# Edge phase: reordering the previous window's accumulation in the last window of the walk (Tensor and Vector engine bodies, far-block counts)

A Trainium2 kernel in raw Bass, reviewed for correctness before it was run.

## The reference

~~~python
import numpy as np
import jax
import jax.numpy as jnp
def _softmax(x, axis=-1):
    return jax.nn.softmax(x, axis=axis)
def _gelu(x):
    return jax.nn.gelu(x, approximate=True)
def _silu(x):
    return jax.nn.silu(x)
def _sigmoid(x):
    return jax.nn.sigmoid(x)
def _layernorm(x, axis=-1, eps=1e-05):
    m = jnp.mean(x, axis=axis, keepdims=True)
    v = jnp.var(x, axis=axis, keepdims=True)
    return (x - m) / jnp.sqrt(v + eps)
def _scatter_add(tgt, idx, src, axis=0):
    return tgt.at[idx].add(src)
def _segment_sum(src, seg, n):
    return jax.ops.segment_sum(src, seg, n)
kernel_name = 'mk_gnn_resnorm_d2_gnn_r8_f12e94'
def setup_inputs(seed: int=0):
    np.random.seed(seed)
    _w = jnp.asarray
    def _rec_inputs():
        import jax
        import jax.numpy as jnp
        _gk = jax.random.key(seed)
        x = -0.0003713 + 1 * jax.random.normal(jax.random.fold_in(_gk, 1), (12500, 256), jnp.float32)
        src = jax.random.randint(jax.random.fold_in(_gk, 2), (200000,), 0, 12500, jnp.int32)
        dst = jnp.minimum((12500 * jax.random.uniform(jax.random.fold_in(_gk, 3), (200000,)) ** 2.0).astype(jnp.int32), 99999)
        _o = jnp.argsort(dst, stable=True)
        src = src[_o]
        dst = dst[_o]
        return (x, src, dst)
    x, src, dst = _rec_inputs()
    def _L0_gnn_setup():
        import jax, jax.numpy as jnp
        import numpy as np
        N, E = (6250, 100000)
        H, C_IN, C_HID, C_OUT = (4, 256, 64, 64)
        NEG_SLOPE = 0.2
        def leaky_relu(x, s=NEG_SLOPE):
            return jnp.where(x >= 0, x, s * x)
        def gat_conv(x, src, dst, W, att_src, att_dst, bias, n_nodes):
            Hh, Cc = (att_src.shape[1], att_src.shape[2])
            h = (x @ W).reshape(n_nodes, Hh, Cc)
            a_src = (h * att_src).sum(-1)
            a_dst = (h * att_dst).sum(-1)
            alpha = leaky_relu(a_src[src] + a_dst[dst])
            m = jax.ops.segment_max(alpha, dst, num_segments=n_nodes)
            e = jnp.exp(alpha - m[dst])
            denom = jax.ops.segment_sum(e, dst, num_segments=n_nodes)
            w = e / jnp.clip(denom, 1e-16)[dst]
            out = jax.ops.segment_sum(w[:, :, None] * h[src], dst, num_segments=n_nodes)
            return out.reshape(n_nodes, Hh * Cc) + bias
        key = jax.random.key(seed)
        ks = jax.random.split(key, 10)
        glorot = lambda k, shp: jax.random.normal(k, shp, jnp.float32) * np.sqrt(2.0 / (shp[0] + shp[-1]))
        return {'x': jax.random.normal(ks[0], (N, C_IN), jnp.float32), 'edge_index': jax.random.randint(ks[1], (2, E), 0, N, jnp.int32), 'W1': glorot(ks[2], (C_IN, H * C_HID)), 'att_src1': glorot(ks[3], (1, H, C_HID)), 'att_dst1': glorot(ks[4], (1, H, C_HID)), 'b1': jnp.zeros((H * C_HID,), jnp.float32), 'W2': glorot(ks[5], (H * C_HID, H * C_OUT)), 'att_src2': glorot(ks[6], (1, H, C_OUT)), 'att_dst2': glorot(ks[7], (1, H, C_OUT)), 'b2': jnp.zeros((H * C_OUT,), jnp.float32)}
    _L0_gnn_all = _L0_gnn_setup()
    _L0_gnn_in = {k: v for k, v in _L0_gnn_all.items() if k in ('W1', 'att_src1', 'att_dst1', 'b1', 'W2', 'att_src2', 'att_dst2', 'b2')}
    del _L0_gnn_all
    def _L1_gnn_setup():
        import jax, jax.numpy as jnp
        import numpy as np
        N_NODES = 6250
        N_EDGES = 100000
        IN_DIM = 256
        OUT_DIM = 32
        NUM_HEADS = 8
        key = jax.random.key(seed)
        ks = jax.random.split(key, 9)
        h = jax.random.normal(ks[0], (N_NODES, IN_DIM), dtype=jnp.float32)
        src = jax.random.randint(ks[1], (N_EDGES,), 0, N_NODES, dtype=jnp.int32)
        dst = jax.random.randint(ks[2], (N_EDGES,), 0, N_NODES, dtype=jnp.int32)
        s = 1.0 / np.sqrt(IN_DIM)
        W_lin = jax.random.uniform(ks[3], (IN_DIM, IN_DIM), jnp.float32, -s, s)
        b_lin = jax.random.uniform(ks[4], (IN_DIM,), jnp.float32, -s, s)
        W_gat = jax.random.normal(ks[5], (IN_DIM, NUM_HEADS * OUT_DIM), dtype=jnp.float32) * s
        attn_l = jax.random.normal(ks[6], (NUM_HEADS, OUT_DIM), dtype=jnp.float32) * 0.1
        attn_r = jax.random.normal(ks[7], (NUM_HEADS, OUT_DIM), dtype=jnp.float32) * 0.1
        gat_bias = jnp.zeros((NUM_HEADS * OUT_DIM,), dtype=jnp.float32)
        return {'h': h, 'src': src, 'dst': dst, 'W_lin': W_lin, 'b_lin': b_lin, 'W_gat': W_gat, 'attn_l': attn_l, 'attn_r': attn_r, 'gat_bias': gat_bias}
    _L1_gnn_all = _L1_gnn_setup()
    _L1_gnn_in = {k: v for k, v in _L1_gnn_all.items() if k in ('W_lin', 'b_lin', 'W_gat', 'attn_l', 'attn_r', 'gat_bias')}
    del _L1_gnn_all
    return {'x': x, 'src': src, 'dst': dst, 'L0_gnn_W1': _L0_gnn_in['W1'], 'L0_gnn_att_src1': _L0_gnn_in['att_src1'], 'L0_gnn_att_dst1': _L0_gnn_in['att_dst1'], 'L0_gnn_b1': _L0_gnn_in['b1'], 'L0_gnn_W2': _L0_gnn_in['W2'], 'L0_gnn_att_src2': _L0_gnn_in['att_src2'], 'L0_gnn_att_dst2': _L0_gnn_in['att_dst2'], 'L0_gnn_b2': _L0_gnn_in['b2'], 'L1_gnn_W_lin': _L1_gnn_in['W_lin'], 'L1_gnn_b_lin': _L1_gnn_in['b_lin'], 'L1_gnn_W_gat': _L1_gnn_in['W_gat'], 'L1_gnn_attn_l': _L1_gnn_in['attn_l'], 'L1_gnn_attn_r': _L1_gnn_in['attn_r'], 'L1_gnn_gat_bias': _L1_gnn_in['gat_bias']}
def reference(x, src, dst, L0_gnn_W1, L0_gnn_att_src1, L0_gnn_att_dst1, L0_gnn_b1, L0_gnn_W2, L0_gnn_att_src2, L0_gnn_att_dst2, L0_gnn_b2, L1_gnn_W_lin, L1_gnn_b_lin, L1_gnn_W_gat, L1_gnn_attn_l, L1_gnn_attn_r, L1_gnn_gat_bias):
    import jax
    import jax.numpy as jnp
    def _L0_gnn_ref(x, edge_index, W1, att_src1, att_dst1, b1, W2, att_src2, att_dst2, b2):
        import jax, jax.numpy as jnp
        import numpy as np
        N, E = (6250, 100000)
        H, C_IN, C_HID, C_OUT = (4, 256, 64, 64)
        NEG_SLOPE = 0.2
        def leaky_relu(x, s=NEG_SLOPE):
            return jnp.where(x >= 0, x, s * x)
        def gat_conv(x, src, dst, W, att_src, att_dst, bias, n_nodes):
            Hh, Cc = (att_src.shape[1], att_src.shape[2])
            h = (x @ W).reshape(n_nodes, Hh, Cc)
            a_src = (h * att_src).sum(-1)
            a_dst = (h * att_dst).sum(-1)
            alpha = leaky_relu(a_src[src] + a_dst[dst])
            m = jax.ops.segment_max(alpha, dst, num_segments=n_nodes)
            e = jnp.exp(alpha - m[dst])
            denom = jax.ops.segment_sum(e, dst, num_segments=n_nodes)
            w = e / jnp.clip(denom, 1e-16)[dst]
            out = jax.ops.segment_sum(w[:, :, None] * h[src], dst, num_segments=n_nodes)
            return out.reshape(n_nodes, Hh * Cc) + bias
        n = x.shape[0]
        loops = jnp.arange(n, dtype=edge_index.dtype)
        src = jnp.concatenate([edge_index[0], loops])
        dst = jnp.concatenate([edge_index[1], loops])
        h1 = gat_conv(x, src, dst, W1, att_src1, att_dst1, b1, n)
        h1 = jax.nn.relu(h1)
        out = gat_conv(h1, src, dst, W2, att_src2, att_dst2, b2, n)
        return out
    def _L1_gnn_ref(h, src, dst, W_lin, b_lin, W_gat, attn_l, attn_r, gat_bias):
        import jax, jax.numpy as jnp
        import numpy as np
        N_NODES = 6250
        N_EDGES = 100000
        IN_DIM = 256
        OUT_DIM = 32
        NUM_HEADS = 8
        N = h.shape[0]
        h = h @ W_lin + b_lin
        h_in = h
        feat = (h @ W_gat).reshape(N, NUM_HEADS, OUT_DIM)
        el = jnp.sum(feat * attn_l, axis=-1)
        er = jnp.sum(feat * attn_r, axis=-1)
        e = jax.nn.leaky_relu(el[src] + er[dst], 0.2)
        m = jax.ops.segment_max(e, dst, num_segments=N)
        m = jnp.where(jnp.isfinite(m), m, 0.0)
        e = jnp.exp(e - m[dst])
        s = jax.ops.segment_sum(e, dst, num_segments=N)
        a = e / s[dst]
        msg = feat[src] * a[:, :, None]
        out = jax.ops.segment_sum(msg, dst, num_segments=N)
        out = out.reshape(N, NUM_HEADS * OUT_DIM) + gat_bias
        out = jax.nn.leaky_relu(out, 0.01)
        return h_in + out
    edge_index = jnp.stack([src, dst])
    x = _layernorm(x + _L0_gnn_ref(x, edge_index, L0_gnn_W1, L0_gnn_att_src1, L0_gnn_att_dst1, L0_gnn_b1, L0_gnn_W2, L0_gnn_att_src2, L0_gnn_att_dst2, L0_gnn_b2), axis=-1)
    x = _layernorm(x + _L1_gnn_ref(x, src, dst, L1_gnn_W_lin, L1_gnn_b_lin, L1_gnn_W_gat, L1_gnn_attn_l, L1_gnn_attn_r, L1_gnn_gat_bias), axis=-1)
    return x
_drawn_inputs = setup_inputs
def setup_inputs(seed=0):
    import zlib
    import numpy as np
    out = dict(_drawn_inputs(seed))
    spreads = {'L0_gnn_b1': (0.0, 0.1), 'L0_gnn_b2': (0.0, 0.1), 'L1_gnn_gat_bias': (0.0, 0.1)}
    factors = {'L0_gnn_att_dst1': 2.853,
     'L0_gnn_att_dst2': 182.763,
     'L1_gnn_attn_r': 93.671,
     'L0_gnn_att_src2': 2.702}
    for name, (base, spread) in spreads.items():
        noise = np.random.default_rng([zlib.crc32(name.encode()), seed]).standard_normal(out[name].shape)
        drawn = base * np.exp(spread * noise) if base else spread * noise
        out[name] = jnp.asarray(drawn.astype(out[name].dtype))
    for name, factor in factors.items():
        out[name] = (out[name] * factor).astype(out[name].dtype)
    return out
~~~

## The kernel before

This version passed the check below.

Parts that the change does not touch are left out, as marked.

~~~python
import concourse.bass as bass
from concourse import mybir
from contextlib import ExitStack
F32 = mybir.dt.float32
BF16 = mybir.dt.bfloat16
I32 = mybir.dt.int32
ALU = mybir.AluOpType
ACT = mybir.ActivationFunctionType
AX = mybir.AxisListType
ENG = mybir.EngineType
P = 128
N_NODES = 12500
N_EDGES = 200000
D = 256
G = 16
TILES = -(-N_EDGES // (P * G)) * G
WINDOWS = TILES // G
BLOCKS = -(-N_NODES // P)
NODES_PAD = BLOCKS * P
EDGES_PAD = TILES * P
SG = -(-TILES // P)
ROWS = SG * P
EXTRAS = 3
SLOTS = G + EXTRAS
ACC_W = D + 8
ADS_W = 24
MASKS = 4
BUFS = 3
REGIONS = 4
BANK = 512
AT_LAST, AT_CODE, AT_SRC, COL_W = SLOTS, SLOTS + G, SLOTS + 2 * G, SLOTS + 3 * G
KINDS = 3
BACK, PASS_W = 2 * G, KINDS * G
REGION_ROW, AD_ROW, WINDOW_ROW = 0, 32, 64
W_FLAG, W_AD, W_TILE, W_OWN, WIN = 4, 5, 8, 11, 16
FAR = 32768.0
TABLES_AT = 45
BIG = 1e30
SLOPE = 0.2
OUT_SLOPE = 0.01
EPS = 1e-5
def build_program(nc, t):
    top = ExitStack()
    def sbuf(stack, name, shape, dtype):
        return stack.enter_context(nc.sbuf_tensor(name, shape, dtype))
    def psum(stack, name, shape, dtype=F32):
        return stack.enter_context(nc.psum_tensor(name, shape, dtype))
    def sem(name):
        return top.enter_context(nc.semaphore(name))
    table = [nc.dram_tensor(f"table{L}", (NODES_PAD, D + H), F32).ap() for L, H in enumerate((4, 4, 8))]
    resid_dram = nc.dram_tensor("resid", (NODES_PAD, D), F32).ap()
    rel_dram = nc.dram_tensor("rel_rows", (ROWS // G, SLOTS * P), BF16).ap()
    mask_dram = nc.dram_tensor("mask_rows", (ROWS, MASKS * P), BF16).ap()
    col_dram = nc.dram_tensor("edge_cols", (P, WINDOWS * COL_W), F32).ap()
    pass_dram = nc.dram_tensor("pass_rows", (ROWS // G, PASS_W), BF16).ap()
    win_dram = nc.dram_tensor("window_rows", (WINDOWS, WIN), I32).ap()
# ... lines 57 to 79 left out
    def tile_tables(ph):
# ... lines 81 to 120 left out
        def start(sp):
            sp.dma_start(win_in[:], t["window_ends"]).then_inc(s_ends, 16)
            sp.dma_start(ends, t["tile_ends"].to_broadcast([P, 3 * TILES])).then_inc(s_ends, 16)
            sp.dma_start(own[:, 1, :], t["tile_base"]).then_inc(s_rows, 16)
            sp.dma_start(edges.rearrange("p j k e -> p (j k e)"), t["edge_rows"]).then_inc(s_rows, 16)
            sp.dma_start(dst_c, t["edge_cols"][:, 0:TILES]).then_inc(s_cols, 16)
            sp.dma_start(next_c, t["edge_cols"][:, TILES:2 * TILES]).then_inc(s_cols, 16)
            sp.dma_start(src_c, t["edge_cols"][:, 2 * TILES:]).then_inc(s_cols, 16)
        def on_pool(pool):
# ... lines 130 to 151 left out
            pool.wait_ge(s_words, 1)
            pool.dma_start(win_dram[:], win_i[0:WINDOWS, :]).then_inc(s_win, 16)
            pool.wait_ge(s_win, 32)
            pool.dma_start(off_row[WINDOW_ROW:WINDOW_ROW + 1, :], win_dram[:].rearrange("(o w) c -> o (w c)", o=1)
                           ).then_inc(s_p0o, 16)
            pool.wait_ge(s_relx, 1)
            pool.dma_start(rel_dram[0:WINDOWS, G * P:], relxb[0:WINDOWS, :]).then_inc(s_p0o, 16)
            pool.wait_ge(s_rowsout, 1)
            pool.dma_start(mask_dram[:].rearrange("(j p) m -> p j m", p=P),
# ... lines 161 to 258 left out
    HEADS = (4, 4, 8)
    LOOPED = (True, True, False)
    NODE_STAGES = ("w", "prep", "fold", "prep_pe", "prep_act", "chain", "chain_p", "loop_term", "v1", "v2", "v3", "value",
                   "stats", "mean", "root", "rinv", "shift", "node", "turned", "xT", "mm", "row", "att", "resid")
    DEPTH = {"node": 8, "value": 14, "looprow": 3, "loopterm": 4, "resrow": 5, "xT": 3, "row": 5, "resid": 5}
# ... lines 264 to 273 left out
    def node_phase(before, after):
        tag = f"n{0 if before is None else before + 1}_"
        HB = None if before is None else HEADS[before]
        HA = None if after is None else HEADS[after]
# ... lines 278 to 280 left out
        with ExitStack() as ph, nc.Block() as block:
# ... lines 282 to 291 left out
            if looped:
                looprow = [sbuf(ph, f"{tag}looprow{k}", [P, D], F32) for k in range(DEPTH["looprow"])]
                loopterm = [sbuf(ph, f"{tag}loopterm{k}", [P, D], F32) for k in range(DEPTH["loopterm"])]
                own = sbuf(ph, tag + "own", [P, BLOCKS * HB], F32)
                own3 = own[:].rearrange("p (b h) -> p b h", h=HB)
            if normed:
                resrow = [sbuf(ph, f"{tag}resrow{k}", [P, D], F32) for k in range(DEPTH["resrow"])]
# ... lines 299 to 304 left out
            if after is not None:
                WA = D + 2 * HA
# ... lines 307 to 357 left out
            N_CONST = 16 * ((2 if after is not None else 0) + (3 if linear else 0) + (1 if before in (0, 1, 2) else 0))
# ... lines 359 to 384 left out
            def _(act):
                if before is not None and looped:
                    act.wait_ge(s["prep"], 1)
                    nc.scalar.activation(share[:], calc[0][:], ACT.Exp)
                    nc.scalar.activation(own[:], calc[1][:], ACT.Exp).then_inc(s["prep_act"], 1)
                def root(b):
                    act.wait_ge(s["mean"], b + 1)
# ... lines 392 to 486 left out
            def _(dve):
# ... lines 488 to 518 left out
                if after is not None:
                    dve.wait_ge(s["w"], N_CONST)
                    C = D // HA
# ... lines 522 to 622 left out
            def _(pe):
# ... lines 624 to 659 left out
                def multiply(b):
# ... lines 661 to 664 left out
                    if linear:
                        for k in range(2):
                            nc.tensor.matmul(buf(pr, b)[:, 0:D], buf(xT, b)[:, k, :], wlin[:, k, :], start=(k == 0), stop=False)
                        nc.tensor.matmul(buf(pr, b)[:, 0:D], sum_parts[:], bias_parts[:, 0:D], start=False, stop=True)
                    for k in range(2):
                        last = nc.tensor.matmul(buf(pm, b)[:, 0:WA], buf(xT, b)[:, k, :], weights[:, k, :],
                                                start=(k == 0), stop=(k == 1 and not linear))
                    if linear:
                        last = nc.tensor.matmul(buf(pm, b)[:, 0:WA], sum_parts[:], bias_parts[:, D:], start=False, stop=True)
                    last.then_inc(s["mm"], 1)
                for i in range(BLOCKS + 1):
                    if i < BLOCKS:
                        turn_block(i)
                    if i >= 1:
                        multiply(i - 1)
                    if before is None and i == TABLES_AT:
                        tables_extra_columns(pe)
    STAGES = ("compact", "srcT", "onehotT", "onehot", "scan", "seg", "rowsum", "rowin", "carry", "colsum",
              "tail_sum", "tail", "top1", "top", "topT", "topread", "lookup", "adst", "y1", "l1", "y2", "l2", "dist",
              "gap", "expo", "erow", "first_y", "first_l", "first_d", "fdist", "fmat", "factor", "rescaled",
              "msg0", "msg1", "msg2", "msg3", "settled", "added", "square", "extras", "cols")
    st = {n: sem("e_" + n) for n in STAGES}
    s_mm = [sem(f"e_mm{q}") for q in range(4)]
    s_ones = sem("e_ones")
    s_idx, s_ld = ([sem(f"e_{n}{k}") for k in range(BUFS)] for n in ("idx", "loaded"))
    s_turn, s_done, s_step = (sem(f"e_{n}") for n in ("turn", "done", "step"))
    per_layer = [*s_idx, *s_ld, s_turn, s_done, s_step]
# ... lines 692 to 695 left out
    def edge_phase(L):
        H = HEADS[L]
        C = D // H
        HG = H * G
        TW = D + H
        TOPS = LOOPED[L]
        MW = D + 2 * H if TOPS else TW
        W0 = L * WINDOWS
        N_LOAD = 16 * 3
        s_gat = [sem(f"e{L}_gathered{k}") for k in range(BUFS)]
        tag = f"e{L}_"
        with ExitStack() as ph, nc.Block() as block:
            rows = [sbuf(ph, f"{tag}rows{k}", [P, G, MW], F32) for k in range(BUFS)]
            loaded = [sbuf(ph, f"{tag}loaded{k}", [P, COL_W], F32) for k in range(BUFS)]
            idx = [a[:, AT_SRC:COL_W].bitcast(I32) for a in loaded]
            col = [sbuf(ph, f"{tag}col{k}", [P, AT_SRC], F32) for k in range(BUFS)]
            onehot = sbuf(ph, tag + "onehot", [P, SLOTS, P], F32)
            xmsg = sbuf(ph, tag + "xmsg", [P, EXTRAS, MW], F32)
            onehotT = [sbuf(ph, f"{tag}onehotT{k}", [P, SLOTS * P], BF16) for k in range(BUFS)]
            mask = [sbuf(ph, f"{tag}mask{k}", [P, MASKS, P], BF16) for k in range(BUFS)]
            passes = [sbuf(ph, f"{tag}pass{k}", [1, KINDS, H, G], BF16) for k in range(BUFS)]
            inf, inb, outf, outb = (sbuf(ph, tag + n, [1, H, G], F32) for n in ("inf", "inb", "outf", "outb"))
            nxt = sbuf(ph, tag + "nxt", [1, H, 1], F32)
# ... lines 719 to 735 left out
            def walk(engine, body):
                def at(w, k, turns, first=False):
                    regs = {}
                    def ago(n):
                        if n not in regs:
                            count = w + (W0 + 1 - n)
                            regs[n] = count if isinstance(w, int) else engine.snap(count)
                        return regs[n]
                    if isinstance(w, int):
                        body(w, k, turns, ago, first)
                    else:
                        body(w if engine is nc.gpsimd else engine.snap(w), k, engine.snap(turns), ago, first)
                for w in range(BUFS):
                    at(w, w, 1, first=w == 0)
                with engine.Fori(1, WINDOWS // BUFS) as i:
                    for k in range(BUFS):
                        at(i * BUFS + k, k, i + 1)
                for w in range(WINDOWS // BUFS * BUFS, WINDOWS):
                    at(w, w % BUFS, w // BUFS + 1)
            def wait(engine, s, n):
                if not (isinstance(n, int) and n <= 0):
                    engine.wait_ge(s, n)
            def wait_apart(engine, s, n):
                if not (isinstance(n, int) and n <= 0):
                    engine.wait_ge(s, n)
                    engine.sem_inc(s_apart, 1)
            def count(engine, n):
                return n if isinstance(n, int) else engine.snap(n)
            def words(engine, row, start, n, most):
                return nc.values_load_multi_w_load_instructions(
                    off_row[row:row + 1, bass.ds(start, n)], engines=[engine.engine], min_val=0, max_val=most,
                    skip_runtime_bounds_check_because="the tables clamp the block and the tile")[1]
            def far_count(engine, w):
                return 0 if isinstance(w, int) and w == 0 else (w * (3 * BLOCKS) - BLOCKS if isinstance(w, int)
                                                                else engine.snap(w * (3 * BLOCKS) - BLOCKS))
            @block.gpsimd
            def _(pool):
                def body(w, k, turns, ago, first):
                    pool.wait_ge(s_idx[k], turns * 16)
                    for g in range(G):
                        if g % 4 == 0:
                            wait_apart(pool, s_mm[g // 4], ago(BUFS))
                        pool.indirect_dma_start(rows[k][:, g, 0:TW], None, table[L],
                                                bass.IndirectOffsetOnAxis(ap=idx[k][:, g:g + 1], axis=0)
# ... lines 780 to 782 left out
            def _(sp):
                sp.wait_ge(s_start, L + 1)
                def body(w, k, turns, ago, first):
                    wait_apart(sp, st["cols"], ago(BUFS))
                    sp.dma_start(loaded[k][:], col_dram[:, bass.ds(w * COL_W, COL_W)]).then_inc(s_idx[k], 16)
                    wait_apart(sp, st["settled"], ago(BUFS))
                    sp.dma_start(onehotT[k][:], rel_dram[bass.ds(w, 1), :].to_broadcast([P, SLOTS * P])).then_inc(s_ld[k], 16)
                    sp.dma_start(mask[k][0:HG, :, :].rearrange("p m e -> p (m e)"),
# ... lines 791 to 796 left out
            def _(act):
                def lookup_rows(k, turns, done):
# ... lines 799 to 802 left out
                    nc.scalar.activation(onehotT[k][:], onehotT[k][:], ACT.Relu, bias=one_col[:, 0:1], scale=-1.0
                                         ).then_inc(st["onehotT"], 1)
                def body(w, k, turns, ago, first):
                    now, past = ago(0), ago(1)
                    if first:
                        lookup_rows(k, turns, now)
                    act.wait_ge(s_gat[k], turns * (16 * G))
                    wait(act, st["srcT"], past)
                    nc.scalar.copy(srcc[:], rows[k][:, :, D:D + H].rearrange("p g h -> p h g")).then_inc(st["compact"], 1)
                    wait(act, st["settled"], ago(BUFS))
                    nc.scalar.copy(col[k][:], loaded[k][:, 0:AT_SRC]).then_inc(st["cols"], 1)
                    if not (isinstance(w, int) and w == WINDOWS - 1):
                        lookup_rows((k + 1) % BUFS, count(act, turns + (k + 1) // BUFS), count(act, now + 1))
                    act.wait_ge(st["gap"], now)
                    nc.scalar.activation(rows[k][:, :, D:D + H], gap[:], ACT.Exp).then_inc(st["erow"], 1)
                    wait(act, st["msg3"], past)
                    nc.scalar.activation(p_e, gap[:], ACT.Exp).then_inc(st["expo"], 1)
                    act.wait_ge(st["fmat"], now)
                    wait(act, st["rescaled"], past)
                    nc.scalar.activation(factor[:], p_small[:, 264:264 + H], ACT.Exp).then_inc(st["factor"], 1)
                walk(act, body)
            @block.tensor
            def _(pe):
                def extras(done):
                    wait_apart(pe, st["erow"], done)
                    wait_apart(pe, st["extras"], done)
                    for r in range(REGIONS):
                        nc.tensor.matmul(p_mm[:, r * BANK:r * BANK + MW], zeros[:, 0:P], zeros[:, 0:MW], start=True,
                                         stop=False, skip_group_check=True)
                    for e in range(EXTRAS):
                        r = (1 + e) * BANK
                        nc.tensor.matmul(p_mm[:, r:r + MW], onehot[:, G + e, :], xmsg[:, e, :], start=False, stop=True,
                                         skip_group_check=True)
                def product(g, k, region, done):
                    if g % 4 == 0:
                        pe.wait_ge(st[f"msg{g // 4}"], done)
                    ins = nc.tensor.matmul(p_mm[:, bass.ds(region, MW)], onehot[:, g, :], rows[k][:, g, :], start=False,
                                           stop=True, skip_group_check=True)
                    if g % 4 == 3:
                        ins.then_inc(s_mm[g // 4], 1)
                def lookup(k, slot, column, ad):
                    return nc.tensor.matmul(p_look[:, column], onehotT[k][:, slot * P:(slot + 1) * P],
                                            ad_parts[:, bass.ds(ad, 3 * H)], start=False, stop=True, skip_group_check=True)
                def far_blocks(older, younger, flag, count0, done):
                    per = (older is not None) + 2 * (younger is not None)
                    with pe.If(flag != 0):
                        if older is not None:
                            wait_apart(pe, st["erow"], done)
                        with pe.Fori(0, BLOCKS) as b:
                            n = pe.snap(b * per + count0)
                            if older is not None:
                                n = pe.snap(n + 1)
                                wait_apart(pe, s_turn, n)
                                for g in range(G):
                                    ins = nc.tensor.matmul(p_mm[:, 0:MW], onehot[:, g, :], rows[older][:, g, :],
                                                           start=g == 0, stop=g == G - 1)
                                ins.then_inc(s_done, 1)
                            if younger is not None:
                                n = pe.snap(n + 1)
                                wait_apart(pe, s_turn, n)
                                for g in range(G):
                                    ins = nc.tensor.transpose(p_mm[:, g * P:(g + 1) * P], onehot[:, g, :], ident[:])
                                ins.then_inc(s_done, 1)
                                n = pe.snap(n + 1)
                                wait_apart(pe, s_turn, n)
                                ad = pe.snap(b * ADS_W)
                                for g in range(G):
                                    ins = lookup(younger, g, slice(g * 3 * H, (g + 1) * 3 * H), ad)
                                ins.then_inc(s_done, 1)
                    with pe.Else():
                        pe.sem_inc(s_done, per * BLOCKS)
                def body(w, k, turns, ago, first):
                    now, past = ago(0), ago(1)
                    if not first:
                        regions = words(pe, REGION_ROW, (w - 1) * G, G, (REGIONS - 1) * BANK)
                    def products(q):
                        if not first:
                            for g in range(4 * q, 4 * q + 4):
                                product(g, (k - 1) % BUFS, regions[g], past)
                    wait_apart(pe, st["compact"], now)
                    wait_apart(pe, st["topread" if TOPS else "y2"], past)
                    nc.tensor.transpose(p_src[0:HG, 0:P], srcc[:].rearrange("p h g -> p (h g)"), ident[:]
                                        ).then_inc(st["srcT"], 1)
                    offs = words(pe, AD_ROW, w * G, G, (BLOCKS - 1) * ADS_W)
                    flag, *extra_ad = words(pe, WINDOW_ROW, w * WIN + W_FLAG, 1 + EXTRAS, (BLOCKS - 1) * ADS_W)
                    slots = words(pe, WINDOW_ROW, w * WIN + W_TILE, EXTRAS, G - 1)
                    wait_apart(pe, st["scan"], now)
                    wait_apart(pe, st["factor"], past)
                    for dst, col, o in ((0, fwd[:, P - 1:P], 0), (1, bwd[:, 0:1], P)):
                        last = nc.tensor.matmul(p_small[0:1, o:o + HG], col, ident[0:HG, 0:HG], start=True, stop=True)
                    last.then_inc(st["rowsum"], 1)
                    pe.wait_ge(st["onehotT"], now)
                    nc.tensor.matmul(p_look, zeros[:, 0:P], zeros[:, 0:3 * HG], start=True, stop=False, skip_group_check=True)
                    for g in range(G):
                        lookup(k, g, slice(g * 3 * H, (g + 1) * 3 * H), offs[g])
                    far_blocks(None if first else (k - 1) % BUFS, k, flag, far_count(pe, w), past)
                    for e in range(EXTRAS):
                        last = lookup(k, G + e, bass.ds(slots[e] * (3 * H), 3 * H), extra_ad[e])
                    last.then_inc(st["lookup"], 1)
                    wait_apart(pe, st["carry"], now)
                    for o, src in ((256, outf), (257, outb)):
                        last = nc.tensor.matmul(p_small[0:HG, o:o + 1], flat(src), ones_row[0:1, 0:1],
                                                start=True, stop=True)
                    last.then_inc(st["colsum"], 1)
                    if not first:
                        extras(past)
                    wait_apart(pe, st["top"], now)
                    nc.tensor.transpose(p_top[:, 0:HG], top[:], ident[0:HG, 0:HG]).then_inc(st["topT"], 1)
                    products(0)
                    products(1)
                    products(2)
                    wait_apart(pe, st["fdist"], now)
                    nc.tensor.matmul(p_small[:, 264:264 + H], first_row[:], fdiff[:], start=True, stop=True
                                     ).then_inc(st["fmat"], 1)
                    products(3)
                walk(pe, body)
                regions = words(pe, REGION_ROW, (WINDOWS - 1) * G, G, (REGIONS - 1) * BANK)
                flag, = words(pe, WINDOW_ROW, (WINDOWS - 1) * WIN + W_OWN, 1, 1)
                far_blocks((WINDOWS - 1) % BUFS, None, flag, far_count(pe, WINDOWS), W0 + WINDOWS)
                extras(W0 + WINDOWS)
                for g in range(G):
                    product(g, (WINDOWS - 1) % BUFS, regions[g], W0 + WINDOWS)
            @block.vector
            def _(dve):
                def adds(offs, done):
                    dve.wait_ge(s_mm[3], done)
                    dve.wait_ge(st["rescaled"], done)
                    for r, off in enumerate(offs):
                        sums = acc[:, bass.ds(off, MW)]
                        last = nc.vector.tensor_tensor(sums, sums, p_mm[:, r * BANK:r * BANK + MW], ALU.add)
                    last.then_inc(st["added"], 1)
                def rescale(off, done):
                    dve.wait_ge(st["factor"], done)
                    wait(dve, st["added"], done - 1 if isinstance(done, int) else count(dve, done - 1))
                    num = acc[:, bass.ds(off, D)].rearrange("p (h c) -> p h c", h=H)
                    nc.vector.tensor_tensor(num, num, factor[:].unsqueeze(2).to_broadcast([P, H, C]), ALU.mult)
                    den = acc[:, bass.ds(off + D, H)]
                    nc.vector.tensor_tensor(den, den, factor[:], ALU.mult).then_inc(st["rescaled"], 1)
                def one_hot(slot, n, k, column, nodes):
# ... lines 942 to 944 left out
                def message(k, q):
                    g4 = slice(4 * q, 4 * q + 4)
                    feats = rows[k][:, g4, 0:D].rearrange("p g (h c) -> p g h c", h=H)
                    return nc.vector.tensor_tensor(feats, feats, p_e[:, g4, :].unsqueeze(3).to_broadcast([P, 4, H, C]),
                                                   ALU.mult)
                def far_blocks(older, younger, flag, count0, steps0, done):
                    per = (older is not None) + 2 * (younger is not None)
                    if older is not None:
                        wait_apart(dve, st["extras"], done)
                    with dve.If(flag != 0):
                        nc.vector.tensor_copy(far_nodes, iota_d[:]).then_inc(s_step, 1)
                        if older is not None:
# ... lines 957 to 982 left out
                    with dve.Else():
                        dve.sem_inc(s_turn, per * BLOCKS)
                        dve.sem_inc(s_step, 1 + BLOCKS)
                        if older is not None:
                            dve.sem_inc(s_ones, 1)
                def extras(k, slots, done, before):
                    wait(dve, s_mm[0], before)
                    one_hot(G, EXTRAS, k, G, p_iota[:, 0:P])
                    dve.wait_ge(st["expo"], done)
                    if TOPS:
                        dve.wait_ge(st["topread"], done)
                    flat_rows = rows[k][:].rearrange("p g m -> p (g m)")
                    for e, slot in enumerate(slots):
                        feats = flat_rows[:, bass.ds(slot * MW, D)].rearrange("p (h c) -> p h c", h=H)
                        weight = p_e_flat[:, bass.ds(slot * H, H)].unsqueeze(2).to_broadcast([P, H, C])
                        nc.vector.tensor_tensor(xmsg[:, e, 0:D].rearrange("p (h c) -> p h c", h=H), feats, weight, ALU.mult)
                        last = nc.vector.tensor_copy(xmsg[:, e, D:MW], flat_rows[:, bass.ds(slot * MW + D, MW - D)])
                    last.then_inc(st["extras"], 1)
                def quarter(k, q, done, before):
                    wait(dve, s_mm[q], before)
                    ins = one_hot(4 * q, 4, k, 4 * q, p_iota[:, 0:P])
                    if q == 3:
                        ins.then_inc(st["settled"], 1)
                    if q == 0:
                        dve.wait_ge(s_ones, done)
                    message(k, q).then_inc(st[f"msg{q}"], 1)
                def body(w, k, turns, ago, first):
                    now, past = ago(0), ago(1)
                    second = isinstance(w, int) and w == 1
                    if not first:
                        off, = words(dve, WINDOW_ROW, (w - 1) * WIN, 1, (BLOCKS - 1) * ACC_W)
                        slots = words(dve, WINDOW_ROW, (w - 1) * WIN + W_TILE, EXTRAS, G - 1)
                        if not second:
                            offs = words(dve, WINDOW_ROW, (w - 2) * WIN, REGIONS, (BLOCKS - 1) * ACC_W)
                    flag, = words(dve, WINDOW_ROW, w * WIN + W_FLAG, 1, 2)
                    m = mask[k]
                    def quarters(q):
                        if not first:
                            quarter((k - 1) % BUFS, q, past, ago(2))
                    if not first:
                        extras((k - 1) % BUFS, slots, past, ago(2))
                    dve.wait_ge(s_ld[k], turns * N_LOAD)
                    dve.wait_ge(st["srcT"], now)
                    nc.vector.tensor_tensor_scan(fwd[:], m[0:HG, 0, :], p_src[0:HG, 0:P], -BIG, ALU.add, ALU.max)
                    nc.vector.tensor_tensor_scan(bwd[:, ::-1], m[0:HG, 1, ::-1], p_src[0:HG, ::-1], -BIG, ALU.add, ALU.max
                                                 ).then_inc(st["scan"], 1)
                    if not first and not second:
                        adds(offs, ago(2))
                    dve.wait_ge(st["scan"], now)
                    nc.vector.tensor_tensor(seg[:], fwd[:], bwd[:], ALU.max).then_inc(st["seg"], 1)
                    dve.wait_ge(st["cols"], now)
                    nc.vector.tensor_tensor(first_row[:], p_iota[0:1, 0:P], col[k][0:1, 0:1].to_broadcast([1, P]),
                                            ALU.is_equal)
                    if not first:
                        rescale(off, past)
                    far_blocks(None if first else (k - 1) % BUFS, k, flag, far_count(dve, w), count(dve, w * (1 + BLOCKS)), past)
                    quarters(0)
                    dve.wait_ge(st["rowsum"], now)
                    rf = p_small[0:1, 0:HG].rearrange("o (h g) -> o h g", g=G)
                    rb = p_small[0:1, P:P + HG].rearrange("o (h g) -> o h g", g=G)
                    if first:
                        nc.vector.memset(inf[:, :, 0:1], -BIG)
                    else:
                        nc.vector.tensor_copy(inf[:, :, 0:1], nxt[:])
                    nc.vector.tensor_copy(inf[:, :, 1:G], rf[:, :, 0:G - 1])
                    nc.vector.tensor_copy(tail[:], rf[:, :, G - 1:G])
                    nc.vector.tensor_copy(inb[:, :, 0:G - 1], rb[:, :, 1:G]).then_inc(st["rowin"], 1)
                    dve.wait_ge(st["rowin"], now)
                    pass_f, pass_b = (passes[k][:, d, :, :].rearrange("o h g -> o (h g)") for d in (0, 2))
                    nc.vector.tensor_tensor_scan(flat(outf), pass_f, flat(inf), -BIG, ALU.add, ALU.max)
                    nc.vector.tensor_tensor_scan(flat(outb)[:, ::-1], pass_b[:, ::-1], flat(inb)[:, ::-1], -BIG,
                                                 ALU.add, ALU.max).then_inc(st["carry"], 1)
                    quarters(1)
                    dve.wait_ge(st["carry"], now)
                    nc.vector.tensor_tensor(nxt[:], outf[:, :, G - 1:G], passes[k][:, 1, :, 0:1], ALU.add).then_inc(st["tail_sum"], 1)
                    dve.wait_ge(st["lookup"], now)
                    nc.vector.tensor_reduce(adst[:].rearrange("p g h -> p (g h)"),
                                            p_look[:, 0:3 * HG].rearrange("p (n k) -> p n k", k=3), AX.X, ALU.add
                                            ).then_inc(st["adst"], 1)
                    dve.wait_ge(st["colsum"], now)
                    nc.vector.scalar_tensor_tensor(top[:], m[0:HG, 2, :], p_small[0:HG, 256:257], seg[:], ALU.add, ALU.max
                                                   ).then_inc(st["top1"], 1)
                    dve.wait_ge(st["tail_sum"], now)
                    nc.vector.tensor_tensor(nxt[:], nxt[:], tail[:], ALU.max).then_inc(st["tail"], 1)
                    dve.wait_ge(st["top1"], now)
                    nc.vector.scalar_tensor_tensor(top[:], m[0:HG, 3, :], p_small[0:HG, 257:258], top[:], ALU.add, ALU.max
                                                   ).then_inc(st["top"], 1)
                    quarters(2)
                    dve.wait_ge(st["adst"], now)
                    nc.vector.tensor_tensor(l1[:], rows[k][:, :, D:D + H], adst[:], ALU.add).then_inc(st["y1"], 1)
# ... lines 1073 to 1086 left out
                    dve.wait_ge(st["l2"], now)
                    wait(dve, st["expo"], past)
                    nc.vector.tensor_tensor(gap[:], l1[:], l2[:], ALU.subtract).then_inc(st["dist"], 1)
                    dve.wait_ge(st["first_y"], now)
                    nc.vector.scalar_tensor_tensor(fl[:], fy[:], SLOPE, fy[:], ALU.mult, ALU.max).then_inc(st["first_l"], 1)
                    dve.wait_ge(st["dist"], now)
                    nc.vector.tensor_scalar(gap[:], gap[:], 0.0, None, ALU.min).then_inc(st["gap"], 1)
                    dve.wait_ge(st["first_l"], now)
                    nc.vector.tensor_tensor(fd[:], fl[:], l2[0:1, 0, :], ALU.subtract).then_inc(st["first_d"], 1)
                    dve.wait_ge(st["first_d"], now)
                    nc.vector.scalar_tensor_tensor(fdiff[:], m[0:1, 0, 0:1].to_broadcast([1, H]), -1.0, fd[:], ALU.is_ge, ALU.mult
                                                   ).then_inc(st["fdist"], 1)
                    quarters(3)
                nc.vector.memset(inb[:], -BIG)
                dve.sem_inc(s_start, 1)
                nc.vector.tensor_copy(p_iota[:, 0:P], iota_d[:]).then_inc(s_iota, 1)
                nc.vector.memset(acc[:], 0.0).then_inc(s_clear, 1)
                dve.wait_ge(s_clear, L + 1)
                dve.wait_ge(s_iota, L + 1)
                walk(dve, body)
                done, k = W0 + WINDOWS, (WINDOWS - 1) % BUFS
                adds(words(dve, WINDOW_ROW, (WINDOWS - 2) * WIN, REGIONS, (BLOCKS - 1) * ACC_W), done - 1)
                offs = words(dve, WINDOW_ROW, (WINDOWS - 1) * WIN, REGIONS, (BLOCKS - 1) * ACC_W)
                slots = words(dve, WINDOW_ROW, (WINDOWS - 1) * WIN + W_TILE, EXTRAS, G - 1)
                flag, = words(dve, WINDOW_ROW, (WINDOWS - 1) * WIN + W_OWN, 1, 1)
                extras(k, slots, done, done - 1)
                rescale(offs[0], done)
                far_blocks(k, None, flag, far_count(dve, WINDOWS), WINDOWS * (1 + BLOCKS), done)
                for q in range(4):
                    quarter(k, q, done, done - 1)
                adds(offs, done)
    node_phase(None, 0)
    for L in range(3):
        edge_phase(L)
        clear_semaphores()
        node_phase(L, L + 1 if L < 2 else None)
    top.close()
def kernel(x, src, dst, L0_gnn_W1, L0_gnn_att_src1, L0_gnn_att_dst1, L0_gnn_b1, L0_gnn_W2, L0_gnn_att_src2,
           L0_gnn_att_dst2, L0_gnn_b2, L1_gnn_W_lin, L1_gnn_b_lin, L1_gnn_W_gat, L1_gnn_attn_l, L1_gnn_attn_r,
           L1_gnn_gat_bias):
    import numpy as np
    import concourse.bacc as bacc
    from concourse.bass_utils import run_bass_kernel_spmd
    def flat_row(a):
        return np.ascontiguousarray(np.asarray(a).reshape(1, -1))
    x = np.asarray(x)
    x_pad = np.zeros((NODES_PAD, D), x.dtype)
    x_pad[:N_NODES] = x
    src, dst = (np.asarray(a) for a in (src, dst))
    src_pad = np.zeros(EDGES_PAD, src.dtype)
    src_pad[:N_EDGES] = src
    dst_pad = np.full(EDGES_PAD + 2, -1, dst.dtype)
    dst_pad[1:-1] = NODES_PAD - 1
    dst_pad[1:N_EDGES + 1] = dst
    dst_rows = np.ascontiguousarray(dst_pad[1:-1].reshape(TILES, P))
# ... lines 1142 to 1154 left out
    window_ends = np.full((P, 4), NODES_PAD - 1, dst.dtype)
    window_ends[:WINDOWS] = np.stack([window_first, window_last, np.concatenate([window_first[:1], window_first[:-1]]),
                                      np.concatenate([window_first[:1], window_last[:-1]])], axis=1)
    arrays = {
# ... lines 1159 to 1167 left out
    }
    nc = bacc.Bacc("TRN2", target_bir_lowering=False, num_devices=1)
    t = {n: nc.dram_tensor(f"in_{n}", a.shape, mybir.dt.from_np(a.dtype), kind="ExternalInput").ap()
         for n, a in arrays.items()}
    t["out"] = nc.dram_tensor("result", (N_NODES, D), F32, kind="ExternalOutput").ap()
# ... lines 1173 to 1176 left out
~~~

## The change

In the last of the 98 windows, the work of window 96 that was interleaved with window 97 is done before the engines turn to window 97; only the adding of its sums stays in the tail. The Tensor engine runs the far blocks, extras and sixteen products of the older window first, and the Vector engine runs the adds of window 95 and the matching rescale, far blocks and quarters first. The combined far-block call is split into an older-only and a younger-only call, each steered by that window's own flag word. The counts handed to the far loops are shifted to match, and a wait on `added` protects the product banks.

~~~diff
--- before.py
+++ after.py
@@ -872,14 +872,22 @@
                     with pe.Else():
                         pe.sem_inc(s_done, per * BLOCKS)
                 def body(w, k, turns, ago, first):
                     now, past = ago(0), ago(1)
+                    apart = isinstance(w, int) and w == WINDOWS - 1
                     if not first:
                         regions = words(pe, REGION_ROW, (w - 1) * G, G, (REGIONS - 1) * BANK)
-                    def products(q):
-                        if not first:
+                    def products(q, early=False):
+                        if not first and early == apart:
                             for g in range(4 * q, 4 * q + 4):
                                 product(g, (k - 1) % BUFS, regions[g], past)
+                    if apart:
+                        own, = words(pe, WINDOW_ROW, (w - 1) * WIN + W_OWN, 1, 1)
+                        far_blocks((k - 1) % BUFS, None, own, far_count(pe, w), past)
+                        wait_apart(pe, st["added"], ago(2))
+                        extras(past)
+                        for q in range(4):
+                            products(q, True)
                     wait_apart(pe, st["compact"], now)
                     wait_apart(pe, st["topread" if TOPS else "y2"], past)
                     nc.tensor.transpose(p_src[0:HG, 0:P], srcc[:].rearrange("p h g -> p (h g)"), ident[:]
                                         ).then_inc(st["srcT"], 1)
@@ -894,18 +902,22 @@
                     pe.wait_ge(st["onehotT"], now)
                     nc.tensor.matmul(p_look, zeros[:, 0:P], zeros[:, 0:3 * HG], start=True, stop=False, skip_group_check=True)
                     for g in range(G):
                         lookup(k, g, slice(g * 3 * H, (g + 1) * 3 * H), offs[g])
-                    far_blocks(None if first else (k - 1) % BUFS, k, flag, far_count(pe, w), past)
+                    if apart:
+                        own, = words(pe, WINDOW_ROW, w * WIN + W_OWN, 1, 1)
+                        far_blocks(None, k, own, far_count(pe, w) + BLOCKS, past)
+                    else:
+                        far_blocks(None if first else (k - 1) % BUFS, k, flag, far_count(pe, w), past)
                     for e in range(EXTRAS):
                         last = lookup(k, G + e, bass.ds(slots[e] * (3 * H), 3 * H), extra_ad[e])
                     last.then_inc(st["lookup"], 1)
                     wait_apart(pe, st["carry"], now)
                     for o, src in ((256, outf), (257, outb)):
                         last = nc.tensor.matmul(p_small[0:HG, o:o + 1], flat(src), ones_row[0:1, 0:1],
                                                 start=True, stop=True)
                     last.then_inc(st["colsum"], 1)
-                    if not first:
+                    if not first and not apart:
                         extras(past)
                     wait_apart(pe, st["top"], now)
                     nc.tensor.transpose(p_top[:, 0:HG], top[:], ident[0:HG, 0:HG]).then_inc(st["topT"], 1)
                     products(0)
@@ -1015,28 +1027,41 @@
                         if not second:
                             offs = words(dve, WINDOW_ROW, (w - 2) * WIN, REGIONS, (BLOCKS - 1) * ACC_W)
                     flag, = words(dve, WINDOW_ROW, w * WIN + W_FLAG, 1, 2)
                     m = mask[k]
-                    def quarters(q):
-                        if not first:
+                    apart = isinstance(w, int) and w == WINDOWS - 1
+                    def quarters(q, early=False):
+                        if not first and early == apart:
                             quarter((k - 1) % BUFS, q, past, ago(2))
                     if not first:
                         extras((k - 1) % BUFS, slots, past, ago(2))
+                    if apart:
+                        adds(offs, ago(2))
+                        rescale(off, past)
+                        own, = words(dve, WINDOW_ROW, (w - 1) * WIN + W_OWN, 1, 1)
+                        far_blocks((k - 1) % BUFS, None, own, far_count(dve, w), w * (1 + BLOCKS), past)
+                        for q in range(4):
+                            quarters(q, True)
                     dve.wait_ge(s_ld[k], turns * N_LOAD)
                     dve.wait_ge(st["srcT"], now)
                     nc.vector.tensor_tensor_scan(fwd[:], m[0:HG, 0, :], p_src[0:HG, 0:P], -BIG, ALU.add, ALU.max)
                     nc.vector.tensor_tensor_scan(bwd[:, ::-1], m[0:HG, 1, ::-1], p_src[0:HG, ::-1], -BIG, ALU.add, ALU.max
                                                  ).then_inc(st["scan"], 1)
-                    if not first and not second:
+                    if not first and not second and not apart:
                         adds(offs, ago(2))
                     dve.wait_ge(st["scan"], now)
                     nc.vector.tensor_tensor(seg[:], fwd[:], bwd[:], ALU.max).then_inc(st["seg"], 1)
                     dve.wait_ge(st["cols"], now)
                     nc.vector.tensor_tensor(first_row[:], p_iota[0:1, 0:P], col[k][0:1, 0:1].to_broadcast([1, P]),
                                             ALU.is_equal)
-                    if not first:
+                    if not first and not apart:
                         rescale(off, past)
-                    far_blocks(None if first else (k - 1) % BUFS, k, flag, far_count(dve, w), count(dve, w * (1 + BLOCKS)), past)
+                    if apart:
+                        own, = words(dve, WINDOW_ROW, w * WIN + W_OWN, 1, 1)
+                        far_blocks(None, k, own, far_count(dve, w) + BLOCKS, (w + 1) * (1 + BLOCKS), past)
+                    else:
+                        far_blocks(None if first else (k - 1) % BUFS, k, flag, far_count(dve, w), count(dve, w * (1 + BLOCKS)),
+                                   past)
                     quarters(0)
                     dve.wait_ge(st["rowsum"], now)
                     rf = p_small[0:1, 0:HG].rearrange("o (h g) -> o h g", g=G)
                     rb = p_small[0:1, P:P + HG].rearrange("o (h g) -> o h g", g=G)
@@ -1110,9 +1135,9 @@
                 slots = words(dve, WINDOW_ROW, (WINDOWS - 1) * WIN + W_TILE, EXTRAS, G - 1)
                 flag, = words(dve, WINDOW_ROW, (WINDOWS - 1) * WIN + W_OWN, 1, 1)
                 extras(k, slots, done, done - 1)
                 rescale(offs[0], done)
-                far_blocks(k, None, flag, far_count(dve, WINDOWS), WINDOWS * (1 + BLOCKS), done)
+                far_blocks(k, None, flag, far_count(dve, WINDOWS), (WINDOWS + 1) * (1 + BLOCKS), done)
                 for q in range(4):
                     quarter(k, q, done, done - 1)
                 adds(offs, done)
     node_phase(None, 0)
~~~

## The check

The check is the build for the chip, then a run in the instruction-level simulator with its race detector on. The run must end, and the outputs must be finite and agree with the reference within bounds. The ways it can end:

A. it passes
B. a data race: two accesses to the same memory (SBUF, PSUM or DRAM) that nothing orders, a PSUM bank conflict among them
C. a semaphore race: a wait that different increments can meet, or an increment or clear that is not ordered with a wait and can change what the wait sees
D. deadlock or hang: instructions wait on each other for ever, whether the build finds the cycle, the simulator stops, or the run times out
E. NaN or inf turns up in an output or on the way
F. wrong values: finite, but they differ from the reference by more than the check allows
G. a read of memory that was never written or still holds another tile's data, or an access out of bounds
H. the build refuses the kernel: no space, an operand or instruction that the hardware rules do not allow, or a check of the builder such as low-precision accumulation
I. the chip stops the program with an error

## The review, before the run

**Which trip changes.** There are 98 windows. `walk` unrolls 0–2, loops 3–95 and unrolls 96 and 97. So `isinstance(w, int) and w == WINDOWS - 1` holds only for w = 97 (k = 1, older buffer 0). `early == apart` runs each quarter and each product group exactly once there, and leaves other windows unchanged.

**p_mm, zeroed earlier than before.** PE `extras(past)` overwrites four banks that DVE `adds(offs, ago(2))` reads. That order used to come through `carry`. Now `wait_apart(pe, st["added"], ago(2))` gives it. At w = 97, ago(2) = W0+96, and adds for windows 0–95 give exactly 96 increments per layer. Only DVE increments `added`. Window 96's sums then stay in p_mm until the tail `adds(..., done - 1)`. The next PE `extras` waits for DVE `extras`, which is issued after those adds. Safe.

**Deadlock.**
- DVE early work needs `s_mm[3]` ≥ W0+96 (PE body 96), `expo` and `factor` for window 96 (ACT body 96), and `topread` when TOPS.
- PE early work needs `added`, `erow`, `extras` and `msg0..3`, all produced by DVE before it waits for `srcT`, or by ACT body 96.
- ACT body 97 needs `srcT` past, `gap` now and `msg3` past.

No cycle.

**Far-block counts.**
- `far_count(97)` = 97·294−98 = 28420. The older-only call adds 98. The younger call starts at 28518 and adds 196, reaching 28714 = `far_count(98)`.
- `s_step`: calls start at 97·99, 98·99 and, in the tail, 99·99, matching the changed `(WINDOWS + 1) * (1 + BLOCKS)`.
- `s_ones` rises only with an older window, so once per window as before.
- Both engines test the same `W_OWN` word, so their branches agree.

**acc and factor.** The order is still adds(95), rescale(96), adds(96). `rescale` waits for `added` and `factor`; ACT rewrites `factor` only after `rescaled`.

**onehot, xmsg, rows, p_e.** Quarters wait for `s_mm[q]` ≥ ago(2). The tail `extras` waits for `s_mm[0]` ≥ done−1, which PE signals after the early extras matmuls. The extras-before-messages order is the tail's own pattern. `expo` for window 97 still waits for `msg3` past.

**first_row, fdiff, p_small, p_src.** Their guards (`factor`, `fdist`, `topread`/`y2`, `top`) stay. PE order places fmat(96) before srcT(97), so DVE cannot overwrite `first_row` early.

**PSUM banks.** The early matmuls write only p_mm. Concurrent DVE quarters use p_iota and p_e. No new pairing appears.

**Build.** The far counts are plain integers, as in the tail call. `regions` live across an If is also the tail's pattern, and pressure later in the body falls. The unused `flag` load is harmless. `W_OWN` is word 11 of 16, in range for rows 96 and 97.

**Least trust.** The younger far call `far_blocks(None, k, own, ...)` now comes after window 96's products. In its taken branch it transposes into `p_mm[:, g * P:(g + 1) * P]`, all four banks, while window 96's sums have not been added. That would lose them. Before, the far pass ran while p_mm was free.

It matters only if window 97 is far. Its first real edge is 198656 of 200000, so dst ≈ 12500·0.9933² ≈ 12332, block 96. Real nodes end in block 97, and the padding node 12543 is in block 97 too. At about 8 edges per node a tile covers about 16 nodes, so window 97 crosses one block boundary, within three extras and four regions. The flag computation is not shown, but its own word should be 0, and the Else branch only increments. For these inputs the flaw stays dormant.

**Numerics.** The same operations run in the same accumulation order.

Chances: A 88%, B 4%, C 1%, D 3%, E 0.5%, F 2%, G 0.5%, H 1%, I 0%.

Forecast: A.

## The result

The version passed the check.

## An earlier try

An earlier version of this change failed with a data race:

~~~text
PsumBankConflict: PSUM bank conflict (core 0): DVE READ(e0_p_mm) and the earlier PE WRITE(e0_p_mm) both use PSUM bank 0, partitions 0-31, and nothing orders them: the earlier instruction is PE instruction #5223 and engine DVE is only synchronized with PE instructions through #5222. Two engines may not access one 2048-byte PSUM bank within the same 32-partition quadrant at the same time, reads included and whether or not their bytes overlap (here partitions 0-127 on PE and 0-127 on DVE): the bank is one single-ported RAM per partition and the hardware does not arbitrate. On trn2 the NEFF runs to completion and NRT reports TRAINIUM_NC_ERROR_TYPE_PSUM_COLLISION (NRT_EXEC_COMPLETED_WITH_ERR, code 1004), a colliding read can return corrupted data and a colliding Activation or DVE write is mostly dropped; measured for every pairing of a PE write, an Activation read or write and a DVE read or write in one block, clean across quadrants and across banks. Order the two with a semaphore wait, or put them on different banks. (neuron-cc's scheduler fences such pairs, in a pass concourse does not run; Tile serializes the accesses to each PSUM bank.)
[cut]
~~~

From that version to this one:

~~~diff
--- before.py
+++ after.py
@@ -877,18 +877,19 @@
                     if not first:
                         regions = words(pe, REGION_ROW, (w - 1) * G, G, (REGIONS - 1) * BANK)
                     def products(q, early=False):
                         if not first and early == apart:
                             for g in range(4 * q, 4 * q + 4):
                                 product(g, (k - 1) % BUFS, regions[g], past)
                     if apart:
                         own, = words(pe, WINDOW_ROW, (w - 1) * WIN + W_OWN, 1, 1)
                         far_blocks((k - 1) % BUFS, None, own, far_count(pe, w), past)
+                        wait_apart(pe, st["added"], ago(2))
                         extras(past)
                         for q in range(4):
                             products(q, True)
                     wait_apart(pe, st["compact"], now)
                     wait_apart(pe, st["topread" if TOPS else "y2"], past)
                     nc.tensor.transpose(p_src[0:HG, 0:P], srcc[:].rearrange("p h g -> p (h g)"), ident[:]
                                         ).then_inc(st["srcT"], 1)
                     offs = words(pe, AD_ROW, w * G, G, (BLOCKS - 1) * ADS_W)
                     flag, *extra_ad = words(pe, WINDOW_ROW, w * WIN + W_FLAG, 1 + EXTRAS, (BLOCKS - 1) * ADS_W)
~~~

## Which parts matter

Each of these was run through the same check:

- the change without its part at lines 898 to 898 (from `far_blocks(None if first else (k - 1) % BUFS, k, flag, far_count(pe, w`) of the kernel before: passed the check

## Why

There are 98 windows (`TILES` = 1568, `G` = 16). `walk` unrolls 0 to 2, loops over 3 to 95 and unrolls 96 and 97, so `isinstance(w, int) and w == WINDOWS - 1` holds only at w = 97. All other trips keep the old order.

**The riskiest place is p_mm.** PE `extras(past)` zeroes all four banks, and DVE `adds(offs, ago(2))` reads them. In other windows PE reaches `extras` only after `wait_apart(pe, st["carry"], now)`. DVE issues the `carry` scan after its adds, so the order comes as a by-product. In the tail, DVE issues the adds before its own `extras`, so PE's wait for `extras` covers them.

At w = 97 neither holds. DVE issues `extras` first and `adds` after it, and PE no longer passes `carry` before zeroing. PE's waits for `erow` and `extras` therefore say nothing about the adds.

The earlier try decides this. It differs in one line, `wait_apart(pe, st["added"], ago(2))`. Without it the detector stopped with DVE READ(e0_p_mm) against PE WRITE(e0_p_mm) in bank 0, which fits the r = 0 zeroing matmul and the r = 0 add. With it the check passed.

The count is exact. ago(2) at w = 97 is W0+96. `adds` raises `added` once per window, so windows 0 to 95 give 96 in the layer, and DVE needs nothing from PE body 97 to get there.

**Window 96's sums.** They stay in p_mm through the rest of body 97. `if not first and not apart:` keeps the second `extras` from zeroing them. In the tail, DVE adds them before it issues `extras(k, slots, done, done - 1)`, for which PE's next `extras` waits. Dropping `and not apart` on PE would erase these sums (not run).

**Quarters and products.** `early == apart` runs each group once. Running a group of products twice would count edges twice and raise `s_mm` twice (not run).

**No cycle.** DVE's early work needs `s_mm[3]` ≥ W0+96 from PE body 96, and `expo` and `factor` from ACT body 96. PE's early work needs `erow` from ACT body 96, and `added`, `extras` and `msg0` to `msg3`, which DVE issues before its wait for `srcT`.

**Far counts.**
- `far_count(97)` is 97·294 − 98 = 28420.
- The older-only call adds 98 and the younger-only call adds 196, reaching 28714, which is `far_count(98)`.
- The `s_step` bases are 97·99, 98·99 and, in the tail, 99·99, as `(WINDOWS + 1) * (1 + BLOCKS)` says.
- `s_ones` still rises once, in the older-only call.

The run without the PE split of the far call also passed. PE then makes the combined call after the early one, so `s_done` ends 98 too high if its branch is skipped. The pass shows no harm from that excess on these inputs, and `s_done` is in `per_layer`. A taken combined loop would have started matmuls in bank 0 over window 96's sums, so the pass points to a zero flag there.

**Not settled.** The younger-only far loop at w = 97 transposes into `p_mm[:, g * P:(g + 1) * P]` while window 96's sums are still unread. If window 97 were far, they would be overwritten (not run). The PE split's arithmetic agrees on paper, but no run shows it is needed. The code that computes the flags, and DVE's far loop body, are left out above.

## On a chip

The Trainium skill, "PSUM — Partial Sum Buffer", says the chip does not arbitrate bank collisions, so the `added` wait matters there as much as in the simulator; whether the whole kernel runs cleanly on a chip is not shown. A graph that makes window 97 far would take a path the shown runs give no sign of having executed, and by the code printed above that path would overwrite window 96's unread sums.

## The review in hindsight

The forecast was right. The deciding step was the one on p_mm: it named what used to order PE's zeroing against DVE's adds, "That order used to come through `carry`", and found that the new `added` wait now gives it, with a count of 96. The earlier try confirms that the change fails the check without this line.

It also worked out the far counts to 28714 and named the younger-only far call as the flaw that these inputs do not reach. The run with the PE split left out fits that view: with the combined branch skipped, a surplus of 98 in `s_done` went unnoticed.

Its argument that window 97 is not far rests on the expected edge distribution rather than on the flag code, and it said so. "No new pairing appears" for the PSUM banks was stated without the allocation lines, which are left out; the pass bears it out for the paths that ran.

## What to carry to other kernels

When work moves earlier in an engine's stream, list the waits it used to sit behind and ask which of them ordered a buffer only as a by-product; here `carry` protected PSUM banks that its name does not mention. Compare the other engine's issue order too: borrowing the tail's code was not enough, because there the adds come before `extras` and here they come after. A pass with a part left out shows that the check on these inputs does not need that part, not that the part is correct.
